# A change to a kernel

A Trainium2 kernel in raw Bass. Each change is traced through the code before it is run; then its result is given, and at the end why.

## The inputs

From the reference program:

~~~python
kernel_name = 'mk_gps_d2_gnn_r8_24d7ae'
~~~

The reference program's inputs, by name, type and shape:

~~~text
x: float32 [1250, 768]
src: int32 [40000]
dst: int32 [40000]
edge_weight: float32 [40000]
L0_gnn_W1: float32 [768, 768]
L0_gnn_a_src1: float32 [8, 96]
L0_gnn_a_dst1: float32 [8, 96]
L0_gnn_b1: float32 [768]
L0_gnn_W2: float32 [768, 768]
L0_gnn_a_src2: float32 [1, 768]
L0_gnn_a_dst2: float32 [1, 768]
L0_gnn_b2: float32 [768]
L0_mix_W_qkv: float32 [2304, 768]
L0_mix_W_proj: float32 [768, 768]
L0_mix_b_proj: float32 [768]
L0_ffn_Wg: float32 [768, 8]
L0_ffn_W1: float32 [8, 768, 384]
L0_ffn_b1: float32 [8, 384]
L0_ffn_W2: float32 [8, 384, 768]
L0_ffn_b2: float32 [8, 768]
L1_gnn_Wd: float32 [768, 24]
L1_gnn_bd: float32 [24]
L1_gnn_Wu: float32 [24, 768]
L1_gnn_bu: float32 [768]
L1_gnn_W1: float32 [768, 256]
L1_gnn_b1: float32 [256]
L1_gnn_W2: float32 [256, 768]
L1_gnn_b2: float32 [768]
L1_mix_w_qkv: float32 [768, 2304]
L1_mix_w_proj: float32 [768, 768]
L1_mix_ln_in_g: float32 [768]
L1_mix_ln_in_b: float32 [768]
L1_mix_ln_out_g: float32 [768]
L1_mix_ln_out_b: float32 [768]
L1_ffn_w1: float32 [256, 768, 16]
L1_ffn_w2: float32 [768, 256, 16]
~~~

## The kernel

This version passes the check below. Parts that the changes do not touch are left out, as marked.

~~~python
from contextlib import ExitStack
import concourse.bass as bass
from concourse import mybir
ALU = mybir.AluOpType
ACT = mybir.ActivationFunctionType
AXX = mybir.AxisListType.X
F32 = mybir.dt.float32
I32 = mybir.dt.int32
BF16 = mybir.dt.bfloat16
FP16 = mybir.dt.float16
STAGE = 99
NODES, D, EDGES = 1250, 768, 40000
P = 128
TILE = 125
NT = NODES // TILE
KT = D // P
HALF = D // 2
HEADS, HC = 8, D // 8
FH, FD = 12, 64
EXP, DF = 8, 384
# ... lines 21 to 25 left out
SPLINE_H = 8.0 / 13.0
FAR = -1.0e30
COLS = [(0, 312), (624, 313)]
ET = -(-EDGES // P)
WIN = 32
NB = 40
NODES_P = WIN * NB
TB = EDGES * WIN // NODES // P
PRE = 4
SPREAD = 16
CHUNKS = -(-ET // SPREAD)
ECOLS = PRE + 3 * P
KINDS = 4
RING = 8
# ... lines 40 to 45 stand in the diff
        packets[key] = len(packets)
    def piece(*key):
        pieces[key] = len(pieces)
        return key
    def used(*keys):
        for k in keys:
            last[k] = len(packets) - 1
    def transposes(s):
        for i in range(NT):
            packet("T", s, i)
# ... lines 56 to 89 left out
            packet("agg", h - 1)
    transposes("x2")
    token_major("h2", ("gW2", 0), ("gW2", 1))
    packet("srow2", 0)
    packet("srow2", 1)
    for w in range(2):
        packet("drow2", w, 0)
# ... lines 97 to 118 stand in the diff
        packet("ad", n)
    for k in range(KT):
        for n in range(2):
            packet("ah", k, n)
    w = piece("cW1")
    for i in range(NT):
        packet("cg", i)
# ... lines 126 to 153 left out
def build(nc: bass.Bass, A, out):
    packets, pieces, last = make_plan()
    with ExitStack() as ctx:
        def sem(name):
            return ctx.enter_context(nc.semaphore(name))
        R_ACC, R_XT, R_CT, R_AA, R_H, R_WS = 7680, 7500, 7680, 12800, 7760, 7680
        arena = ctx.enter_context(nc.sbuf_tensor("arena", [P, R_ACC + R_XT + R_CT + R_AA + R_H + R_WS], F32))
        small = ctx.enter_context(nc.sbuf_tensor("small", [P, 2080], F32))
        ps = ctx.enter_context(nc.psum_tensor("ps", [P, 4, 1024], F32))
# ... lines 163 to 165 left out
        xt_r = region(R_ACC, R_XT)
        ct_r = region(R_ACC + R_XT, R_CT)
        aa_r = region(R_ACC + R_XT + R_CT, R_AA)
        h_r = region(R_ACC + R_XT + R_CT + R_AA, R_H)
        ws_r = region(R_ACC + R_XT + R_CT + R_AA + R_H, R_WS)
        acc = acc_r.rearrange("p (t d) -> p t d", t=NT)[0:TILE]
        xT = xt_r[:, 0:KT * NODES].rearrange("p (k n) -> p k n", k=KT)
        H = h_r[0:TILE, 0:NT * D].rearrange("p (t d) -> p t d", t=NT)
# ... lines 174 to 178 left out
        ident = cut(128)
# ... lines 180 to 183 left out
        stdv = cut(NT)[0:TILE]
# ... lines 185 to 192 left out
        rz = cut(NT)[0:TILE]
# ... lines 194 to 198 left out
        eb1 = cut(EXP * 3).rearrange("p (e f) -> p e f", e=EXP)
# ... lines 200 to 204 left out
        onesc = cut(1)
        eo = [0]
# ... lines 207 to 220 left out
        zero16 = ecut(256).bitcast(BF16)
# ... lines 222 to 225 left out
        WA = aa_r[0:TILE, :].rearrange("p (t n) -> p t n", t=NT)
# ... lines 227 to 234 left out
        H769 = h_r[0:TILE, 0:NT * (D + 1)].rearrange("p (t c) -> p t c", t=NT)
        negA = aa_r[0:TILE, 0:6250].bitcast(BF16).rearrange("p (t n) -> p t n", t=NT)
        negX = xt_r[0:TILE, 0:6250].bitcast(BF16).rearrange("p (t n) -> p t n", t=NT)
        dummy = aa_r[0:TILE, 6300:6300 + 625].bitcast(BF16)
        arow = aa_r[0:TILE, 7000:7000 + 2 * D].rearrange("p (w d) -> p w d", w=2)
        prod = aa_r[0:TILE, 8560:8560 + 2 * D].rearrange("p (w d) -> p w d", w=2)
        srow = aa_r[0:TILE, 10200:10200 + 2500].rearrange("p (b n) -> p b n", b=2)
# ... lines 242 to 256 stand in the diff
        wd = ws_r[:, 4700:4700 + KT * RANK].rearrange("p (k r) -> p k r", k=KT)
        G1 = xt_r[0:TILE, 0:NT * HID].rearrange("p (t c) -> p t c", t=NT)
        G2 = xt_r[0:TILE, 2560:2560 + NT * HID].rearrange("p (t c) -> p t c", t=NT)
        agT = ct_r[:, 2560:2560 + 2 * NODES].rearrange("p (k n) -> p k n", k=2)
        gtmp = ct_r[0:TILE, 0:NT * HID].rearrange("p (t c) -> p t c", t=NT)
        hin = aa_r[0:TILE, 0:NT * D].rearrange("p (t d) -> p t d", t=NT)
        vK = aa_r[0:TILE, 0:NT * D].rearrange("p (t d) -> p t d", t=NT)
# ... lines 264 to 274 left out
        wslot = [ws_r[:, 2304 * n:2304 * n + 2304] for n in range(3)]
# ... lines 276 to 286 left out
        packet_ready = sem("packet_ready")
# ... lines 288 to 293 left out
        def ev(name):
            if name not in events:
                events[name] = sem("ev_" + name)
            return events[name]
        def slot(g):
            return ps[:, g % 4, :]
# ... lines 300 to 305 left out
        def banks(g, w):
            return slot(g).rearrange("p (b n) -> p b n", b=2)[:, :, 0:w]
        class Tally:
            def __init__(self, engine, semaphore):
                self.engine, self.semaphore, self.n = engine, semaphore, 0
            def step(self, ins):
                ins.then_inc(self.semaphore, 1)
                self.n += 1
                return ins
            def settle(self):
                self.engine.wait_ge(self.semaphore, self.n)
        def take(engine, *key):
            g = packets[key]
            engine.wait_ge(packet_ready, g + 1)
            return g
        def give(ins, g):
            ins.then_inc(slot_free[g % 4], 1)
        def gone(engine, *key):
            g = packets[key]
            for q in range(max(0, g - 3), g + 1):
                engine.wait_ge(slot_free[q % 4], q // 4 + 1)
        def emptied(engine, *key):
            g = packets[key]
            engine.wait_ge(slot_free[g % 4], g // 4 + 1)
        block = ctx.enter_context(nc.Block())
        @block.sync
        def _(sp):
            def load(dst, src, name):
                sp.dma_start(dst, src, allow_slow_non_contiguous=(name == "cols")).then_inc(ev(name), 16)
            sp.wait_ge(ev("raw_filled"), 1)
            for a, t in enumerate((A["src"], A["dst"], A["edge_weight"])):
                t = t.bitcast(F32) if a < 2 else t
                full = t[0:2 * P * P].rearrange("(r p e) -> p r e", r=2, p=P)
# ... lines 339 to 348 left out
            def square(t, lo):
                return t[:, lo:lo + HALF].rearrange("(k p) n -> p k n", p=P)
# ... lines 351 to 353 left out
                  "vWp": (A["L1_mix_w_proj"], 0)}
            order = sorted(pieces, key=pieces.get)
            def send(key):
                n = pieces[key]
                if n >= 3:
                    sp.wait_ge(packet_ready, last[order[n - 3]] + 1)
                name = key[0]
# ... lines 361 to 371 stand in the diff
                elif name == "cW2":
# ... lines 373 to 379 stand in the diff
            sp.wait_ge(ev("rowb_used"), 1)
            load(rowb[0:TILE], A["L0_gnn_b2"].partition_broadcast(TILE), "rowb")
            sp.wait_ge(ev("mo_done"), 1)
            load(arow[:, 0, :], A["L0_gnn_a_src1"].rearrange("h c -> (h c)").partition_broadcast(TILE), "arow")
            load(arow[:, 1, :], A["L0_gnn_a_dst1"].rearrange("h c -> (h c)").partition_broadcast(TILE), "arow")
            for key in order[8:10]:
                send(key)
            sp.wait_ge(ev("rowb_used"), 2)
            load(rowb[0:TILE], A["L0_gnn_b1"].partition_broadcast(TILE), "rowb")
            sp.wait_ge(ev("neg_done"), 1)
            sp.dma_start(A["spill_n"], negA).then_inc(ev("spill"), 16)
            sp.wait_ge(packet_ready, packets["T", "x2", NT - 1] + 1)
            for key in order[10:12]:
                send(key)
            load(arow[:, 0, :], A["L0_gnn_a_src2"].rearrange("h c -> (h c)").partition_broadcast(TILE), "arow")
            load(arow[:, 1, :], A["L0_gnn_a_dst2"].rearrange("h c -> (h c)").partition_broadcast(TILE), "arow")
# ... lines 396 to 412 stand in the diff
            for key in (("cW1",), ("cW2",)):
                send(key)
            sp.wait_ge(ev("rowb_used"), 4)
            load(rowb[0:TILE], A["L1_gnn_b2"].partition_broadcast(TILE), "rowb")
            for key in order:
                if key[0] in ("vWk", "vWv", "vWq", "vWp"):
# ... lines 419 to 422 left out
            for key in order:
                if key[0] == "kW1":
                    n = pieces[key]
                    if n >= 3:
                        if order[n - 3][0] == "kW1":
                            c, b = order[n - 3][1:]
                            sp.wait_ge(ev("s1_mm"), c * NCP + b * 8 + 8)
                        else:
                            sp.wait_ge(packet_ready, last[order[n - 3]] + 1)
# ... lines 432 to 436 left out
                    if key == ("kW1", 0, 0):
                        sp.wait_ge(packet_ready, packets["T", "x4", NT - 1] + 1)
# ... lines 439 to 441 left out
            sp.wait_ge(ev("s1_mm"), (KT - 1) * NCP)
            for q in (2, 3, 4):
                lone(q)
            sp.wait_ge(ev("basis"), KT * NCP)
# ... lines 446 to 449 left out
            sp.wait_ge(packet_ready, packets["s1", 1, 1] + 1)
# ... lines 451 to 453 left out
            for i in range(NT):
                sp.wait_ge(ev("final"), i + 1)
                sp.dma_start(outv[:, i, :], acc[:, i, :]).then_inc(ev("out"), 16)
            sp.wait_ge(ev("out"), 16 * NT)
        @block.gpsimd
        def _(pool):
# ... lines 460 to 464 left out
            pool.memset(onesc, 1.0).then_inc(ev("raw_filled"), 1)
            own.step(pool.affine_select(out=ident, in_=ident, compare_op=ALU.not_equal, fill=1.0, base=0,
                                        pattern=[[-1, P]], channel_multiplier=1))
            own.settle()
            own.step(pool.tensor_copy(ident16, ident))
            own.step(pool.iota(iota_src, [[1, NODES]], base=0, channel_multiplier=0,
                               allow_small_or_imprecise_dtypes=True))
            own.step(pool.iota(iota_b, [[1, WIN]], base=0, channel_multiplier=0,
                               allow_small_or_imprecise_dtypes=True))
            own.step(pool.iota(hi_row[:, 0:376], [[WIN, 47], [0, 8]], base=WIN, channel_multiplier=0,
                               allow_small_or_imprecise_dtypes=True))
            own.step(pool.iota(centre, [[-2, NCP]], base=15, channel_multiplier=0,
                               allow_small_or_imprecise_dtypes=True))
# ... lines 478 to 481 left out
            pool.tensor_scalar(centre, centre, 0.5, 0.0, ALU.mult, ALU.add).then_inc(ev("consts"), 1)
# ... lines 483 to 489 left out
            def unstage(b, par, done):
# ... lines 491 to 494 left out
                pool.tensor_tensor(k[:, :, 3, :], k[:, :, 3, :], k[:, :, 2, :], ALU.add).then_inc(ev("unst_b"), 1)
                pool.wait_ge(ev("unst_b"), done + 1)
                pool.wait_ge(ev("unst_a"), done + 1)
                pool.tensor_tensor(WA[:, :, c], k[:, :, 3, :], k[:, :, 1, :], ALU.add).then_inc(ev("unstaged"), 1)
            with pool.Fori(0, NB // 2) as bp:
                for par in range(2):
                    unstage(bp * 2 + par, par, bp * 2 + par)
            pool.wait_ge(ev("unstaged"), NB + 2)
            for i in range(NT):
                own.step(pool.tensor_tensor(WA[:, i, i * TILE:i * TILE + TILE], WA[:, i, i * TILE:i * TILE + TILE],
# ... lines 505 to 510 stand in the diff
                g = packets[key]
                if g >= 4:
                    pe.wait_ge(slot_free[g % 4], g // 4)
                return g
            def ready(ins):
                ins.then_inc(packet_ready, 1)
            def weights(*key):
                n = pieces[key]
                pe.wait_ge(piece_in[n % 3], arrived(n))
                return wslot[n % 3]
            pe.wait_ge(ev("consts"), 1)
# ... lines 522 to 527 left out
            pe.matmul(ps[0:1, 3, 0:1], flagf[:, 0:1], onesc, start=True, stop=True).then_inc(ev("flag_sum"), 1)
# ... lines 529 to 540 left out
            def open_block(par, b):
                pe.wait_ge(ev("staged"), b + 1)
                for q in range(3):
                    pe.matmul(ps[0:TILE, 2 * par + q // 2, 512 * (q % 2):512 * (q % 2) + (512 if q < 2 else 256)],
                              zero16[:, 0:TILE], zero16[:, 0:512 if q < 2 else 256], start=True, stop=False,
                              skip_group_check=True)
# ... lines 547 to 564 left out
            def transposes(s, src, event):
                for i in range(NT):
                    pe.wait_ge(ev(event), i + 1)
                    g = take_slot("T", s, i)
                    for k in range(KT):
                        o = slot(g)[:, 512 * (k // 3) + TILE * (k % 3):512 * (k // 3) + TILE * (k % 3) + TILE]
                        mm = pe.transpose(o, src[:, i, k * P:k * P + P], ident[0:TILE, 0:TILE])
                    ready(mm)
# ... lines 573 to 583 left out
            def columns(g, n, rows, terms):
                lo, w = COLS[n]
                for b in range(2):
                    for t, (stat, mov) in enumerate(terms):
                        mm = pe.matmul(slot(g)[0:rows, 512 * b:512 * b + w], stat,
                                       mov[:, lo + b * w:lo + b * w + w],
                                       start=(t == 0), stop=(t == len(terms) - 1))
                return mm
# ... lines 592 to 668 left out
            broadcast_row([("drow2", 0, 0), ("drow2", 0, 1)], lambda i: gD1[:, i, 0:1])
            broadcast_row([("drow2", 1, 0), ("drow2", 1, 1)], lambda i: gD2[:, i, 0:1])
            pe.wait_ge(ev("A_in"), HEADS * NT + NT)
            for j in range(NT):
                g = take_slot("agg2", j)
                for b, (lo, w) in enumerate(((0, 385), (385, 384))):
                    for i in range(NT):
# ... lines 676 to 689 stand in the diff
                g = take_slot("cwT", n)
                for i in range(5):
                    mm = pe.transpose(slot(g)[0:EXP, 512 * (i // 4) + TILE * (i % 4):512 * (i // 4) + TILE * (i % 4) + TILE],
                                      cw[:, 5 * n + i, :], ident[0:TILE, 0:TILE])
                ready(mm)
            gone(pe, "cwT", 1)
            for i in range(NT):
                g = take_slot("eb", i)
                for b in range(2):
# ... lines 699 to 723 stand in the diff
                    mm = pe.matmul(slot(g)[0:TILE, j:j + 1], WA[:, i, j * TILE:j * TILE + TILE], onesc[0:TILE],
                                   start=(i == 0), stop=(i == NT - 1))
            ready(mm)
            pe.wait_ge(ev("wd"), 32)
            for n in range(2):
                g = take_slot("ad", n)
                ready(columns(g, n, RANK, [(wd[:, k, :], xT[:, k, :]) for k in range(KT)]))
# ... lines 731 to 784 left out
            for f in range(KT * NCP):
# ... lines 786 to 789 left out
                for o in range(2):
                    for n in range(2):
                        g = packets["s1", o, n]
                        lo, wd_ = COLS[n]
# ... lines 794 to 815 left out
        def _(act):
            own = Tally(act, act_step)
            def leave(g, dst, src, func=ACT.Copy, **kw):
                give(act.activation(dst, src, func, **kw), g)
            act.wait_ge(ev("flag"), 1)
            flag = act.value_load(flagi[0:1, 0:1], min_val=0, max_val=EDGES)
            def stage_block(par, b, tiles):
                act.wait_ge(ev("unstaged"), b + 1)
                act.wait_ge(ev("tiles_done"), (b + 1) * tiles + CREDIT)
                src = ps[0:TILE, 2 * par:2 * par + 2, :].rearrange("p s n -> p (s n)")[:, 0:NT * P]
# ... lines 826 to 836 left out
            def root():
                norms[0] += 1
                act.wait_ge(ev("var"), norms[0])
                act.activation(stdv, stdv, ACT.Sqrt).then_inc(ev("std"), 1)
            def transposed(s):
                for i in range(NT):
                    g = take(act, "T", s, i)
                    dst = xT[:, :, i * TILE:i * TILE + TILE].rearrange("p (b k) n -> p b k n", b=2)
                    leave(g, dst, banks(g, 375).rearrange("p b (k n) -> p b k n", k=3))
            def rows(dst, *keys):
                g = take(act, *keys[0])
                leave(g, dst[:, 0:1000].rearrange("p (b n) -> p b n", b=2), banks(g, 500)[0:TILE])
# ... lines 849 to 854 stand in the diff
                g = take(act, "mk", i)
                if i >= 2:
                    gone(act, "mk", i - 2)
                act.activation(tE[0:TILE, i % 2, 0:D].rearrange("p (b n) -> p b n", b=2),
                               banks(g, HALF)[0:TILE], ACT.Exp).then_inc(ev("exp_in"), 1)
            for i in range(NT):
                g = take(act, "mv", i)
# ... lines 862 to 922 left out
                exponentials(HEADS * NT + i, i, 0, drow[:, 0], None)
            root()
            transposed("xf")
            act.wait_ge(ev("pshift"), 1)
            act.activation(pr, pr, ACT.Exp).then_inc(ev("pexp"), 1)
            for n in range(2):
# ... lines 929 to 942 stand in the diff
            act.activation(dinv, dinv, ACT.Sqrt).then_inc(ev("deg_root"), 1)
            for n in range(2):
                g = take(act, "ad", n)
                lo, w = COLS[n]
                leave(g, uT[:, lo:lo + 2 * w].rearrange("p (b n) -> p b n", b=2), banks(g, w)[0:RANK],
                      ACT.Relu, bias=bd_c[0:RANK])
            for f in range(2):
                for n in range(2):
                    g = take(act, "cb", f, n)
                    lo, w = COLS[n]
# ... lines 953 to 972 left out
            act.wait_ge(ev("consts"), 1)
            for q in range(KT * 4):
# ... lines 975 to 984 left out
                act.activation(kb_[e], kv_[e], ACT.Relu, bias=onesc, scale=-1.0).then_inc(ev("dist"), 1)
# ... lines 986 to 990 left out
            for n in range(2):
                g = take(act, "s1", 0, n)
                lo, w = COLS[n]
# ... lines 994 to 996 left out
            for i in range(NT):
                if i >= 1:
                    act.wait_ge(ev("basis2"), 4 * i)
                for r in range(4):
                    own.step(act.activation(ts[:, 250 * r:250 * r + 250].rearrange("p (c n) -> p c n", c=2),
                                            h1T[:, :, i * TILE:i * TILE + TILE], ACT.Identity,
                                            bias=centre[:, 6 + r:7 + r], scale=1.0 / SPLINE_H))
# ... lines 1004 to 1010 left out
                act.activation(tb, tv, ACT.Relu, bias=onesc, scale=-1.0).then_inc(ev("dist2"), 1)
# ... lines 1012 to 1017 left out
        def _(dve):
            own = Tally(dve, dve_step)
            def chain(ins):
                own.step(ins)
                own.settle()
# ... lines 1023 to 1038 left out
            dve.wait_ge(ev("consts"), 1)
            lo, hi = PRE, PRE + ET
# ... lines 1041 to 1045 left out
            dve.tensor_reduce(flagf[:, 0:1], viol[:, lo:hi], AXX, ALU.add).then_inc(ev("viol"), 1)
# ... lines 1047 to 1050 left out
            def destinations(par, col, count, free, b):
# ... lines 1052 to 1058 left out
                for k in range(3):
                    ins = dve.tensor_tensor(oh_dst[:, par, :, 1 + k, :], oh_dst[:, par, :, 0, :],
# ... lines 1061 to 1063 left out
            def sources(col, tile0):
                for u in range(SPREAD):
                    dve.wait_ge(ev("tiles_done"), tile0 + (u + 1 - RING + CREDIT))
                    dve.tensor_scalar(oh_src[:, u % RING, :], iota_src, src_c[:, bass.ds(col + u, 1)], None,
                                      ALU.is_equal).then_inc(ev("src_hot"), 1)
            def next_block():
                dve.tensor_scalar(iota_b, iota_b, float(WIN), None, ALU.add).then_inc(ev("next_block"), 1)
# ... lines 1071 to 1087 left out
            def layer_norm(s, src, dst):
# ... lines 1089 to 1095 left out
                dve.tensor_scalar(stdv, mv[:, :, 1], LN_EPS, None, ALU.add).then_inc(ev("var"), 1)
# ... lines 1097 to 1099 left out
                for i in range(NT):
                    dve.tensor_scalar(dst[:, i, :], src[:, i, :], mv[:, i, 0:1], rstd[:, i:i + 1],
                                      ALU.subtract, ALU.mult).then_inc(ev("ln_" + s), 1)
            def two(a):
                return a.rearrange("p (b n) -> p b n", b=2)
            def add_packet(i, *key, scalar=1.0):
                g = take(dve, *key)
                give(dve.scalar_tensor_tensor(out=two(acc[:, i, :]), in0=banks(g, HALF)[0:TILE], scalar=scalar,
                                              in1=two(acc[:, i, :]), op0=ALU.mult, op1=ALU.add), g)
# ... lines 1109 to 1147 left out
            dve.tensor_copy(rz, stdv).then_inc(ev("P_in"), 1)
            for p in range(KT):
                for n in range(2):
                    lo, w = COLS[n]
                    g = take(dve, "mq", p, n)
                    feature_map(g, tE[:, n, 0:2 * w], qT[:, p % 2, lo:lo + 2 * w])
                for n in range(2):
                    lo, w = COLS[n]
# ... lines 1156 to 1169 left out
            dve.tensor_copy(rz, stdv).then_inc(ev("mo_done"), 1)
            attn = [0]
            def logits(hv, nh):
# ... lines 1173 to 1182 left out
                dve.tensor_scalar(alS2[:, :, 0:nh], alS[:, :, 0:nh], SPAN, None, ALU.mult).then_inc(ev("al"), 1)
            def shifts(nh):
# ... lines 1185 to 1191 left out
                dve.scalar_tensor_tensor(out=gD2[:, :, 0:nh], in0=d, scalar=SPAN, in1=m, op0=ALU.mult,
                                         op1=ALU.subtract).then_inc(ev("gD"), 1)
# ... lines 1194 to 1197 left out
            def weigh(n, i):
                dve.wait_ge(ev("E_in"), n + 1)
                chain(dve.tensor_tensor(AT[:, i, :], AT[:, i, :], e2[:, n % 2, :], ALU.max))
                dve.scalar_tensor_tensor(out=AT[:, i, :], in0=AT[:, i, :], scalar=1.0, in1=CT[:, i, 0:NODES],
                                         op0=ALU.min, op1=ALU.mult).then_inc(ev("A_in"), 1)
# ... lines 1203 to 1206 left out
            for j in range(NT):
                for q in range(3):
                    g = take(dve, "neg", j, q)
                    n = 4 if q < 2 else 2
                    src = slot(g)[0:TILE, 0:252].bitcast(FP16).rearrange("p (i n) -> p i n", i=4)[:, 0:n, 0:TILE]
                    dst = negA[:, j, 500 * q:500 * q + TILE * n].rearrange("p (i n) -> p i n", i=n)
                    give(dve.tensor_scalar(dst, src, 0.0, FAR, ALU.is_equal, ALU.mult), g)
            gone(dve, "neg", NT - 1, 2)
            dve.tensor_copy(rz, stdv).then_inc(ev("neg_done"), 1)
            for h in range(HEADS):
# ... lines 1217 to 1220 left out
                dve.tensor_copy(rz, stdv).then_inc(ev("smx"), 1)
            shifts(HEADS)
            def aggregate(h):
# ... lines 1224 to 1228 left out
                for b in range(2):
                    ins = dve.tensor_tensor(O[:, 5 * b:5 * b + 5, h * HC:h * HC + HC], v[:, b, :, 0:HC],
# ... lines 1231 to 1243 left out
            for i in range(NT):
                dve.tensor_tensor(O[:, i, :], O[:, i, :], rowb[0:TILE], ALU.add).then_inc(ev("elu_b"), 1)
            dve.wait_ge(ev("elu_b"), NT)
            dve.tensor_copy(rz, stdv).then_inc(ev("rowb_used"), 1)
            for i in range(NT):
                dve.wait_ge(ev("elu_e"), i + 1)
                chain(dve.tensor_scalar(O[:, i, :], O[:, i, :], 0.0, -1.0, ALU.max, ALU.add))
                dve.scalar_tensor_tensor(out=O[:, i, :], in0=aa_r[0:TILE, D * (i % 2):D * (i % 2) + D], scalar=1.0,
                                         in1=O[:, i, :], op0=ALU.min, op1=ALU.add).then_inc(ev("ln_x2"), 1)
# ... lines 1253 to 1263 left out
            for j in range(NT):
# ... lines 1265 to 1267 left out
                chain(dve.reciprocal(rz[:, j:j + 1], rz[:, j:j + 1]))
                own.step(dve.scalar_tensor_tensor(out=acc[:, j, 0:385], in0=slot(g)[0:TILE, 0:385],
                                                  scalar=rz[:, j:j + 1], in1=acc[:, j, 0:385],
                                                  op0=ALU.mult, op1=ALU.add))
                give(dve.scalar_tensor_tensor(out=acc[:, j, 385:D], in0=slot(g)[0:TILE, 512:512 + 383],
                                              scalar=rz[:, j:j + 1], in1=acc[:, j, 385:D],
                                              op0=ALU.mult, op1=ALU.add), g)
# ... lines 1275 to 1283 stand in the diff
            dve.wait_ge(ev("pexp"), 1)
            chain(dve.tensor_reduce(rsum, pr, AXX, ALU.add))
            chain(dve.reciprocal(rsum, rsum))
            chain(dve.tensor_tensor(pr, pr, rsum.unsqueeze(2).broadcast_to([TILE, NT, EXP]), ALU.mult))
            chain(dve.memset(rank, 0.0))
            for e in range(EXP):
                for lo, hi, op in ((0, e, ALU.is_gt), (e + 1, EXP, ALU.is_ge)):
                    if lo < hi:
                        o = cmpb[:, :, lo:hi]
# ... lines 1293 to 1311 stand in the diff
            gone(dve, "deg")
            dve.tensor_copy(rz, dinv).then_inc(ev("deg_in"), 1)
            dve.wait_ge(ev("deg_root"), 1)
            chain(dve.reciprocal(dinv, dinv))
            dve.wait_ge(ev("cols"), 16 * 7)
            for k in range(KT):
                for n in range(2):
                    g = take(dve, "ah", k, n)
                    lo, w = COLS[n]
# ... lines 1321 to 1335 left out
            dve.tensor_copy(rz, dinv).then_inc(ev("rowb_used"), 1)
# ... lines 1337 to 1369 left out
            def fold(q):
                dve.wait_ge(ev("dist"), q + 1)
                dve.tensor_scalar(kv_[q % 2], kv_[q % 2], 2.0, -2.0, ALU.min, ALU.add).then_inc(ev("pieces2"), 1)
            def vacant(f):
                before = {0: 5, 1: 5, 2: 2, 3: 3}[f % 4]
                if f - before >= 0:
                    dve.wait_ge(ev("s1_mm"), f - before + 1)
# ... lines 1377 to 1381 left out
            for q in range(KT * 4):
# ... lines 1383 to 1391 left out
                masked(feat[place(f)], x, (r - 5.5) * SPLINE_H, ALU.is_lt, pulse).then_inc(ev("basis"), 1)
                vacant(f + 1)
                masked(feat[place(f + 1)], x, (r + 2.5) * SPLINE_H, ALU.is_ge, pulse).then_inc(ev("basis"), 1)
# ... lines 1395 to 1400 left out
                masked(feat[place(f + 2)], x, (r - 1.5) * SPLINE_H, ALU.is_lt, inner).then_inc(ev("basis"), 1)
                dve.wait_ge(ev("basis"), f + 3)
                masked(inner, x, (r - 1.5) * SPLINE_H, ALU.is_ge, inner).then_inc(ev("basis"), 1)
            for n in range(2):
                g = take(dve, "s1", 1, n)
                lo, w = COLS[n]
                give(dve.tensor_scalar(two(h1T[:, 1, lo:lo + 2 * w]), banks(g, w), -1.0 / 6.0, None, ALU.mult), g)
            def finish(i):
# ... lines 1409 to 1411 left out
                dve.tensor_copy(rz, dinv).then_inc(ev("final"), 1)
            for i in range(NT):
                fs = tfeat[i % 2]
                dve.wait_ge(ev("dist2"), i + 1)
                dve.tensor_scalar(tv, tv, 2.0, -2.0, ALU.min, ALU.add).then_inc(ev("pieces3"), 1)
# ... lines 1417 to 1423 left out
                masked(fs[0], ts, -4.0, ALU.is_lt, tnq).then_inc(ev("basis2"), 1)
                masked(fs[1], ts, 4.0, ALU.is_ge, tnq).then_inc(ev("basis2"), 1)
                chain(masked(fs[3], tw, 4.0, ALU.is_lt, tnq))
                masked(fs[2], ts, 0.0, ALU.is_lt, fs[3]).then_inc(ev("basis2"), 1)
                dve.wait_ge(ev("basis2"), 4 * i + 3)
                masked(fs[3], ts, 0.0, ALU.is_ge, fs[3]).then_inc(ev("basis2"), 1)
# ... lines 1430 to 1439 left out
def kernel(**inputs):
# ... lines 1441 to 1445 left out
    arrays, A = {}, {}
# ... lines 1447 to 1449 left out
    for n, a in laid.items():
        arrays[f"in_{n}_dram"] = a
        A[n] = nc.dram_tensor(f"in_{n}_dram", a.shape, _mybir.dt.from_np(a.dtype), kind="ExternalInput").ap()
    A["spill_w"] = nc.dram_tensor("spill_w", (TILE, NT, NODES_P), F32).ap()
    A["spill_n"] = nc.dram_tensor("spill_n", (TILE, NT, NODES), BF16).ap()
# ... lines 1455 to 1458 left out
~~~

## The check

Each version is built for the chip and then run in the instruction-level simulator with its race detector on. The run must end, and the outputs must be finite and agree with the reference within bounds. A version can fail by a data race, a semaphore race, a deadlock, NaN or inf, wrong values, a read of memory that it has not written, or a refusal by the build. The simulator fills memory that was never written with NaN and refuses most reads of bytes that still belong to an earlier tile.

## Change 1, to the kernel above

~~~diff
--- before.py
+++ after.py
@@ -40,6 +40,9 @@
 CREDIT = 32
 FRING = 6
 ORDER = (0, 3, 1, 2)
+TAU = 256
+NTAU = (2 * NODES + EXP * (TAU - 1)) // TAU
+FULL = -(-NODES // TAU)
 def make_plan():
     packets, pieces, last = {}, {}, {}
     def packet(*key):
@@ -97,22 +100,26 @@
         packet("drow2", w, 1)
     for j in range(NT):
         packet("agg2", j)
-    transposes("xf")
-    packet("logit")
+    for i in range(NT):
+        packet("T", "xf", i)
+        if i >= 1:
+            packet("logit", i - 1)
+    packet("logit", NT - 1)
+    packet("prefix")
     packet("cwT", 0)
     packet("cwT", 1)
     for i in range(NT):
         packet("eb", i)
-    for e in range(EXP):
-        w = piece("eW1", e)
+    packet("sT", 0, 0)
+    packet("sT", 0, 1)
+    for t in range(NTAU):
         for f in range(3):
-            for n in range(2):
-                packet("eh", e, f, n)
-        used(w)
-        w = piece("eW2", e)
-        for i in range(NT):
-            packet("eo", e, i)
-        used(w)
+            packet("sh", t, f)
+        if t + 1 < NTAU:
+            packet("sT", t + 1, 0)
+            packet("sT", t + 1, 1)
+        for h in range(2):
+            packet("so", t, h)
     transposes("x3")
     packet("deg")
     for n in range(2):
@@ -242,15 +249,45 @@
         drow = xt_r[0:TILE, 0:5000].rearrange("p (b w n) -> p b w n", b=2, w=2)
         e2 = xt_r[0:TILE, 5000:7500].rearrange("p (b n) -> p b n", b=2)
         O = ws_r[0:TILE, 0:NT * D].rearrange("p (t d) -> p t d", t=NT)
-        hT = aa_r[:, 0:7500].rearrange("p (b f n) -> p b f n", b=2, f=3)
-        wg = aa_r[:, 7600:7648].rearrange("p (k e) -> p k e", k=KT)
-        pr = aa_r[0:TILE, 7700:7780].rearrange("p (t e) -> p t e", t=NT)
-        rank = aa_r[0:TILE, 7780:7860].rearrange("p (t e) -> p t e", t=NT)
-        cmpb = aa_r[0:TILE, 7860:7940].rearrange("p (t e) -> p t e", t=NT)
-        cw = aa_r[0:TILE, 7940:8020].rearrange("p (t e) -> p t e", t=NT)
-        rsum = aa_r[0:TILE, 8020:8030]
-        cwT = aa_r[0:EXP, 8100:8100 + NODES]
-        eb2 = aa_r[0:EXP, 9400:9400 + D]
+        ro = [0]
+        def rcut(n):
+            ro[0] += n
+            assert ro[0] <= R_WS
+            return ws_r[:, ro[0] - n:ro[0]]
+        wg = rcut(KT * EXP).rearrange("p (k e) -> p k e", k=KT)
+        pr, rank, cmpb, cw, chosen, posf, ptmp = (rcut(NT * EXP)[0:TILE].rearrange("p (t e) -> p t e", t=NT)
+                                                  for _ in range(7))
+        rsum = rcut(NT)[0:TILE]
+        slotf = rcut(2 * NT)[0:TILE].rearrange("p (k t) -> p k t", k=2)
+        sloti = rcut(2 * NT)[0:TILE].bitcast(I32).rearrange("p (k t) -> p k t", k=2)
+        share = rcut(2 * NT)[0:TILE].rearrange("p (k t) -> p k t", k=2)
+        cwT = rcut(NODES)[0:EXP]
+        eb2 = rcut(D)[0:EXP]
+        before = rcut(P)
+        upto = rcut(EXP * EXP).rearrange("p (e f) -> p e f", e=EXP)
+        sizes = rcut(FULL)
+        taus = rcut(NTAU)
+        full = rcut(EXP * FULL).rearrange("p (e n) -> p e n", e=EXP)
+        ntau = rcut(EXP)
+        sums = rcut(EXP * EXP).rearrange("p (e f) -> p e f", e=EXP)
+        ends = rcut(EXP)
+        begin = rcut(EXP)
+        past = rcut(NTAU * (EXP + 1)).rearrange("p (t e) -> p t e", t=NTAU)
+        isexp = rcut(NTAU * EXP).rearrange("p (t e) -> p t e", t=NTAU)
+        btmp = rcut(NTAU * EXP).rearrange("p (t e) -> p t e", t=NTAU)
+        b1t = rcut(NTAU * 3).rearrange("p (t f) -> p t f", t=NTAU)
+        eidf = rcut(NTAU)
+        eidi = rcut(NTAU).bitcast(I32)
+        w1s = [aa_r[:, 2304 * n:2304 * n + 2304].rearrange("p (k n) -> p k n", k=KT) for n in range(2)]
+        w2s = [aa_r[:, 4608 + 2304 * n:6912 + 2304 * n].rearrange("p (k n) -> p k n", k=3) for n in range(2)]
+        xs2 = [aa_r[:, 9216 + 1536 * n:10752 + 1536 * n].rearrange("p (h d) -> p h d", h=2) for n in range(2)]
+        xsT = [ct_r[:, 1536 * n:1536 * n + 1536].rearrange("p (k n) -> p k n", k=KT) for n in range(2)]
+        hTt = [ct_r[:, 3072 + 768 * n:3840 + 768 * n].rearrange("p (f n) -> p f n", f=3) for n in range(2)]
+        yb = [ct_r[:, 4608 + D * n:4608 + D * n + D] for n in range(3)]
+        back = [[H[:, t, :] for t in range(NT)],
+                [xt_r[0:TILE, D * t:D * t + D] for t in range(NT - 1)] + [ct_r[0:TILE, 6912:6912 + D]]]
+        xs_d = nc.dram_tensor("xs_rows", (NTAU * TAU, D), F32).ap()
+        y_d = nc.dram_tensor("y_rows", (NTAU * TAU, D), F32).ap()
         haT = ct_r[:, 0:KT * NODES].rearrange("p (k n) -> p k n", k=KT)
         uT = ws_r[0:RANK, 6000:6000 + NODES]
         wu = ws_r[0:RANK, 5000:5000 + D]
@@ -361,11 +398,6 @@
                 if name in WT:
                     t, lo = WT[name]
                     dst, src = wslot[n % 3].rearrange("p (k n) -> p k n", k=KT), square(t, lo + HALF * key[1])
-                elif name == "eW1":
-                    dst, src = wslot[n % 3].rearrange("p (k n) -> p k n", k=KT), square(A["L0_ffn_W1"][key[1]], 0)
-                elif name == "eW2":
-                    dst = wslot[n % 3].rearrange("p (k n) -> p k n", k=3)
-                    src = A["L0_ffn_W2"][key[1]].rearrange("(k p) n -> p k n", p=P)
                 elif name == "cW1":
                     dst = wslot[n % 3][:, 0:KT * HID].rearrange("p (k n) -> p k n", k=KT)
                     src = A["L1_gnn_W1"].rearrange("(k p) n -> p k n", p=P)
@@ -373,7 +405,11 @@
                     dst = wslot[n % 3][:, 0:2 * D].rearrange("p (k n) -> p k n", k=2)
                     src = A["L1_gnn_W2"].rearrange("(k p) n -> p k n", p=P)
                 sp.dma_start(dst, src).then_inc(piece_in[n % 3], 16)
+            sp.wait_ge(ev("consts"), 1)
+            load(xs_d.rearrange("(p q) (c n) -> p (q c) n", p=P, c=3),
+                 zero16.bitcast(F32).unsqueeze(1).broadcast_to([P, 3 * NTAU * TAU // P, 256]), "xs_zero")
             sp.wait_ge(ev("adj_all"), 1)
+            sp.wait_ge(ev("xs_zero"), 16)
             sp.dma_start(A["spill_w"], WA).then_inc(ev("spill"), 16)
             for key in order[0:8]:
                 send(key)
@@ -396,17 +432,38 @@
             sp.wait_ge(packet_ready, packets["h2", NT - 1] + 1)
             sp.wait_ge(ev("spill"), 32)
             load(negX, A["spill_n"], "neg_back")
-            sp.wait_ge(packet_ready, packets["agg2", NT - 1] + 1)
             load(wg, A["L0_ffn_Wg"].rearrange("(k p) e -> p k e", p=P), "wg")
             load(eb2, A["L0_ffn_b2"], "wg")
-            ffn = [k for k in order if k[0] in ("eW1", "eW2")]
-            for key in ffn:
-                send(key)
-            sp.wait_ge(packet_ready, packets["eo", EXP - 1, NT - 1] + 1)
+            sp.wait_ge(packet_ready, packets["agg2", NT - 1] + 1)
+            def expert(t):
+                e = sp.value_load(eidi[0:1, t:t + 1], min_val=0, max_val=EXP - 1)
+                if t >= 2:
+                    sp.wait_ge(packet_ready, packets["sh", t - 2, 2] + 1)
+                sp.dma_start(w1s[t % 2], A["L0_ffn_W1"][bass.ds(e, 1)].rearrange("e (k p) n -> p (e k) n", p=P))\
+                    .then_inc(ev(f"w1_{t % 2}"), 16)
+                if t >= 2:
+                    sp.wait_ge(packet_ready, packets["so", t - 2, 1] + 1)
+                sp.dma_start(w2s[t % 2], A["L0_ffn_W2"][bass.ds(e, 1)].rearrange("e (k p) n -> p (e k) n", p=P))\
+                    .then_inc(ev(f"w2_{t % 2}"), 16)
+            def dispatched(t):
+                if t >= 2:
+                    sp.wait_ge(packet_ready, packets["sT", t - 2, 1] + 1)
+                sp.dma_start(xs2[t % 2], xs_d[t * TAU:t * TAU + TAU].rearrange("(h p) d -> p h d", p=P))\
+                    .then_inc(ev(f"xs_{t % 2}"), 16)
+            sp.wait_ge(ev("map"), 1)
+            expert(0)
+            sp.wait_ge(ev("scattered"), 16 * 2 * NT)
+            dispatched(0)
+            dispatched(1)
+            for t in range(1, NTAU):
+                expert(t)
+                if t + 1 < NTAU:
+                    dispatched(t + 1)
+            sp.wait_ge(packet_ready, packets["so", NTAU - 1, 1] + 1)
             load(wd, A["L1_gnn_Wd"].rearrange("(k p) r -> p k r", p=P), "wd")
             load(wu, A["L1_gnn_Wu"], "wd")
-            gone(sp, "eo", EXP - 1, NT - 1)
-            load(WA, A["spill_w"], "wa_back")
+            load(WA[0:120], A["spill_w"][0:120], "wa_back")
+            load(WA[120:TILE], A["spill_w"][120:TILE], "wa_back")
             sp.wait_ge(ev("rowb_used"), 3)
             load(rowb[0:TILE, 0:HID], A["L1_gnn_b1"].partition_broadcast(TILE), "rowb")
             sp.wait_ge(packet_ready, packets["ah", KT - 1, 1] + 1)
@@ -505,6 +562,36 @@
                                             ident[0:TILE, 0:TILE], ALU.add))
             own.settle()
             pool.memset(flagf[0:1, 2:3], 0.0).then_inc(ev("adj_all"), 1)
+            pool.wait_ge(packet_ready, packets["h2", NT - 1] + 1)
+            own.step(pool.memset(before, 1.0))
+            own.step(pool.memset(upto, 1.0))
+            own.step(pool.iota(sizes, [[TAU, FULL]], base=0, channel_multiplier=0,
+                               allow_small_or_imprecise_dtypes=True))
+            own.step(pool.iota(taus, [[1, NTAU]], base=0, channel_multiplier=0,
+                               allow_small_or_imprecise_dtypes=True))
+            own.step(pool.memset(past[:, :, 0:1], 1.0))
+            own.settle()
+            own.step(pool.affine_select(out=before, in_=before, compare_op=ALU.is_gt, fill=0.0, base=0,
+                                        pattern=[[1, P]], channel_multiplier=-1))
+            own.settle()
+            pool.affine_select(out=upto, in_=upto, compare_op=ALU.is_ge, fill=0.0, base=0,
+                               pattern=[[1, EXP], [-1, EXP]], channel_multiplier=0).then_inc(ev("tables"), 1)
+            pool.wait_ge(ev("slots"), 1)
+            pool.wait_ge(ev("ln_xf"), NT)
+            for t in range(NT):
+                for k in range(2):
+                    pool.indirect_dma_start(out=xs_d, out_offset=bass.IndirectOffsetOnAxis(ap=sloti[:, k, t:t + 1], axis=0),
+                                            in_=H[:, t, :], in_offset=None).then_inc(ev("scattered"), 16)
+            for n in range(2 * NTAU):
+                emptied(pool, "so", n // 2, n % 2)
+                pool.dma_start(y_d[n * P:n * P + P], yb[n % 3]).then_inc(ev(f"y_out{n % 3}"), 16)
+            for q in range(3):
+                pool.wait_ge(ev(f"y_out{q}"), 16 * len(range(q, 2 * NTAU, 3)))
+            for t in range(NT):
+                for k in range(2):
+                    pool.indirect_dma_start(out=back[k][t], out_offset=None, in_=y_d,
+                                            in_offset=bass.IndirectOffsetOnAxis(ap=sloti[:, k, t:t + 1], axis=0))\
+                        .then_inc(ev(f"back{t}"), 16)
         @block.tensor
         def _(pe):
             def take_slot(*key):
@@ -676,14 +763,36 @@
                         mm = pe.matmul(slot(g)[0:TILE, 512 * b:512 * b + w], AT[:, i, j * TILE:j * TILE + TILE],
                                        H769[:, i, lo:lo + w], start=(i == 0), stop=(i == NT - 1))
                 ready(mm)
-            transposes("xf", H, "ln_xf")
-            gone(pe, "T", "xf", NT - 1)
+            def logit(i):
+                emptied(pe, "T", "xf", i)
+                g = take_slot("logit", i)
+                for k in range(KT):
+                    mm = pe.matmul(slot(g)[0:TILE, 0:EXP], xT[:, k, i * TILE:i * TILE + TILE], wg[:, k, :],
+                                   start=(k == 0), stop=(k == KT - 1))
+                ready(mm)
             pe.wait_ge(ev("wg"), 32)
-            g = take_slot("logit")
-            for i in range(NT):
+            for i in range(NT):
+                pe.wait_ge(ev("ln_xf"), i + 1)
+                g = take_slot("T", "xf", i)
                 for k in range(KT):
-                    mm = pe.matmul(slot(g)[0:TILE, 8 * i:8 * i + 8], xT[:, k, i * TILE:i * TILE + TILE], wg[:, k, :],
-                                   start=(k == 0), stop=(k == KT - 1))
+                    o = slot(g)[:, 512 * (k // 3) + TILE * (k % 3):512 * (k // 3) + TILE * (k % 3) + TILE]
+                    mm = pe.transpose(o, H[:, i, k * P:k * P + P], ident[0:TILE, 0:TILE])
+                ready(mm)
+                if i >= 1:
+                    logit(i - 1)
+            logit(NT - 1)
+            pe.wait_ge(ev("tables"), 1)
+            pe.wait_ge(ev("chosen"), 1)
+            g = take_slot("prefix")
+            ones = onesc[0:TILE].broadcast_to([TILE, P])
+            pe.matmul(slot(g)[0:TILE, 0:NT * EXP], before[0:TILE, 0:TILE], chosen.rearrange("p t e -> p (t e)"),
+                      start=True, stop=False, skip_group_check=True)
+            for i in range(NT - 1):
+                pe.matmul(slot(g)[0:TILE, EXP * (i + 1):EXP * NT], ones[:, 0:TILE],
+                          chosen[:, i:i + 1, :].broadcast_to([TILE, NT - 1 - i, EXP]),
+                          start=False, stop=(i == NT - 2), skip_group_check=True)
+            for i in range(NT):
+                mm = pe.matmul(slot(g)[:, 512:512 + EXP], ones, chosen[:, i, :], start=(i == 0), stop=(i == NT - 1))
             ready(mm)
             pe.wait_ge(ev("cw"), 1)
             for n in range(2):
@@ -699,25 +808,40 @@
                     mm = pe.matmul(slot(g)[0:TILE, 512 * b:512 * b + HALF], cwT[:, i * TILE:i * TILE + TILE],
                                    eb2[:, b * HALF:b * HALF + HALF], start=True, stop=True)
                 ready(mm)
-            for e in range(EXP):
-                w = weights("eW1", e).rearrange("p (k n) -> p k n", k=KT)
+            def turned(t):
+                pe.wait_ge(ev(f"xs_{t % 2}"), 16 * (t // 2 + 1))
+                for h in range(2):
+                    g = take_slot("sT", t, h)
+                    for k in range(KT):
+                        mm = pe.transpose(slot(g)[:, 512 * (k // 3) + P * (k % 3):512 * (k // 3) + P * (k % 3) + P],
+                                          xs2[t % 2][:, h, k * P:k * P + P], ident)
+                    ready(mm)
+            turned(0)
+            for t in range(NTAU):
+                pe.wait_ge(ev(f"w1_{t % 2}"), 16 * (t // 2 + 1))
+                emptied(pe, "sT", t, 0)
+                emptied(pe, "sT", t, 1)
                 for f in range(3):
-                    for n in range(2):
-                        g = take_slot("eh", e, f, n)
-                        ready(columns(g, n, P, [(w[:, k, f * P:f * P + P], xT[:, k, :]) for k in range(KT)]))
-                w = weights("eW2", e).rearrange("p (k n) -> p k n", k=3)
-                gone(pe, "eh", e, 2, 1)
-                for i in range(NT):
-                    g = take_slot("eo", e, i)
+                    g = take_slot("sh", t, f)
+                    for k in range(KT):
+                        mm = pe.matmul(slot(g)[:, 0:TAU], w1s[t % 2][:, k, f * P:f * P + P], xsT[t % 2][:, k, :],
+                                       start=(k == 0), stop=(k == KT - 1))
+                    ready(mm)
+                if t + 1 < NTAU:
+                    turned(t + 1)
+                pe.wait_ge(ev(f"w2_{t % 2}"), 16 * (t // 2 + 1))
+                for f in range(3):
+                    emptied(pe, "sh", t, f)
+                for h in range(2):
+                    g = take_slot("so", t, h)
                     for b in range(2):
                         for f in range(3):
-                            mm = pe.matmul(slot(g)[0:TILE, 512 * b:512 * b + HALF],
-                                           hT[:, e % 2, f, i * TILE:i * TILE + TILE],
-                                           w[:, f, b * HALF:b * HALF + HALF], start=(f == 0), stop=(f == 2))
+                            mm = pe.matmul(slot(g)[:, 512 * b:512 * b + HALF], hTt[t % 2][:, f, h * P:h * P + P],
+                                           w2s[t % 2][:, f, b * HALF:b * HALF + HALF], start=(f == 0), stop=(f == 2))
                     ready(mm)
             transposes("x3", H, "ln_x3")
             gone(pe, "T", "x3", NT - 1)
-            pe.wait_ge(ev("wa_back"), 16)
+            pe.wait_ge(ev("wa_back"), 32)
             g = take_slot("deg")
             for j in range(NT):
                 for i in range(NT):
@@ -849,6 +973,7 @@
                 g = take(act, *keys[1])
                 leave(g, dst[:, 1000:1250], slot(g)[0:TILE, 0:250])
             root()
+            act.wait_ge(ev("xs_zero"), 16)
             transposed("xn")
             act.wait_ge(ev("spill"), 16)
             for i in range(NT):
@@ -929,14 +1054,19 @@
                 g = take(act, "cwT", n)
                 own.step(act.activation(cwT[:, 625 * n:625 * n + 500], slot(g)[0:EXP, 0:500], ACT.Copy))
                 leave(g, cwT[:, 625 * n + 500:625 * n + 625], slot(g)[0:EXP, 512:637])
-            act.wait_ge(ev("cols"), 16 * 7)
-            for e in range(EXP):
+            def turned(t):
+                for h in range(2):
+                    g = take(act, "sT", t, h)
+                    leave(g, xsT[t % 2][:, :, h * P:h * P + P].rearrange("p (b k) n -> p b k n", b=2),
+                          banks(g, HALF).rearrange("p b (k n) -> p b k n", k=3))
+            turned(0)
+            act.wait_ge(ev("b1t"), 1)
+            for t in range(NTAU):
                 for f in range(3):
-                    for n in range(2):
-                        g = take(act, "eh", e, f, n)
-                        lo, w = COLS[n]
-                        leave(g, hT[:, e % 2, f, lo:lo + 2 * w].rearrange("p (b n) -> p b n", b=2), banks(g, w),
-                              ACT.Relu, bias=eb1[:, e, f:f + 1])
+                    g = take(act, "sh", t, f)
+                    leave(g, hTt[t % 2][:, f, :], slot(g)[:, 0:TAU], ACT.Relu, bias=b1t[:, t, f:f + 1])
+                if t + 1 < NTAU:
+                    turned(t + 1)
             root()
             transposed("x3")
             act.wait_ge(ev("deg_in"), 1)
@@ -1275,9 +1405,10 @@
             gone(dve, "agg2", NT - 1)
             own.settle()
             layer_norm("xf", acc, H)
-            g = take(dve, "logit")
-            give(dve.tensor_copy(pr, slot(g)[0:TILE, 0:80].rearrange("p (t e) -> p t e", t=NT)), g)
-            gone(dve, "logit")
+            for i in range(NT):
+                g = take(dve, "logit", i)
+                give(dve.tensor_copy(pr[:, i, :], slot(g)[0:TILE, 0:EXP]), g)
+            gone(dve, "logit", NT - 1)
             chain(dve.tensor_reduce(rsum, pr, AXX, ALU.max))
             dve.tensor_tensor(pr, pr, rsum.unsqueeze(2).broadcast_to([TILE, NT, EXP]), ALU.subtract)\
                .then_inc(ev("pshift"), 1)
@@ -1293,19 +1424,57 @@
                         chain(dve.tensor_tensor(o, pr[:, :, e:e + 1].broadcast_to([TILE, NT, hi - lo]),
                                                 pr[:, :, lo:hi], op))
                         chain(dve.tensor_tensor(rank[:, :, lo:hi], rank[:, :, lo:hi], o, ALU.add))
+            dve.tensor_scalar(chosen, rank, 1.5, None, ALU.is_lt).then_inc(ev("chosen"), 1)
             chain(dve.scalar_tensor_tensor(out=cw, in0=rank, scalar=1.5, in1=pr, op0=ALU.is_lt, op1=ALU.mult))
             chain(dve.tensor_reduce(rsum, cw, AXX, ALU.add))
             chain(dve.reciprocal(rsum, rsum))
             dve.tensor_tensor(cw, cw, rsum.unsqueeze(2).broadcast_to([TILE, NT, EXP]), ALU.mult)\
                .then_inc(ev("cw"), 1)
-            dve.wait_ge(ev("cw"), 1)
+            g = take(dve, "prefix")
+            counts = slot(g)[:, 512:512 + EXP]
+            chain(dve.tensor_tensor(full, counts.unsqueeze(2).broadcast_to([P, EXP, FULL]),
+                                    sizes.unsqueeze(1).broadcast_to([P, EXP, FULL]), ALU.is_gt))
+            chain(dve.tensor_reduce(ntau, full, AXX, ALU.add))
+            chain(dve.tensor_tensor(sums, ntau.unsqueeze(1).broadcast_to([P, EXP, EXP]), upto, ALU.mult))
+            chain(dve.tensor_reduce(ends, sums, AXX, ALU.add))
+            chain(dve.tensor_tensor(begin, ends, ntau, ALU.subtract))
+            give(dve.scalar_tensor_tensor(out=posf, in0=begin[0:TILE].unsqueeze(1).broadcast_to([TILE, NT, EXP]),
+                                          scalar=float(TAU), in1=slot(g)[0:TILE, 0:NT * EXP].rearrange("p (t e) -> p t e", t=NT),
+                                          op0=ALU.mult, op1=ALU.add), g)
+            gone(dve, "prefix")
+            for k in range(2):
+                chain(dve.scalar_tensor_tensor(out=ptmp, in0=rank, scalar=float(k), in1=posf, op0=ALU.is_equal,
+                                               op1=ALU.mult))
+                chain(dve.tensor_reduce(slotf[:, k, :], ptmp, AXX, ALU.add))
+            dve.tensor_copy(sloti, slotf).then_inc(ev("slots"), 1)
+            chain(dve.tensor_tensor(past[:, :, 1:EXP + 1], ends.unsqueeze(1).broadcast_to([P, NTAU, EXP]),
+                                    taus.unsqueeze(2).broadcast_to([P, NTAU, EXP]), ALU.is_le))
+            chain(dve.tensor_reduce(eidf, past[:, :, 1:EXP + 1], AXX, ALU.add))
+            chain(dve.tensor_scalar(eidf, eidf, EXP - 1.0, None, ALU.min))
+            dve.tensor_copy(eidi, eidf).then_inc(ev("map"), 1)
+            chain(dve.tensor_tensor(isexp, past[:, :, 0:EXP], past[:, :, 1:EXP + 1], ALU.subtract))
+            dve.wait_ge(ev("cols"), 16 * 7)
+            for f in range(3):
+                chain(dve.tensor_tensor(btmp, isexp, eb1[:, :, f].unsqueeze(1).broadcast_to([P, NTAU, EXP]), ALU.mult))
+                chain(dve.tensor_reduce(b1t[:, :, f], btmp, AXX, ALU.add))
+            for k in range(2):
+                chain(dve.scalar_tensor_tensor(out=ptmp, in0=rank, scalar=float(k), in1=cw, op0=ALU.is_equal,
+                                               op1=ALU.mult))
+                chain(dve.tensor_reduce(share[:, k, :], ptmp, AXX, ALU.add))
+            dve.tensor_copy(rz, stdv).then_inc(ev("b1t"), 1)
             for i in range(NT):
                 add_packet(i, "eb", i)
+            for n in range(2 * NTAU):
+                g = take(dve, "so", n // 2, n % 2)
+                if n >= 3:
+                    dve.wait_ge(ev(f"y_out{n % 3}"), 16 * (n // 3))
+                give(dve.tensor_copy(two(yb[n % 3]), banks(g, HALF)), g)
             gone(dve, "eb", NT - 1)
-            for e in range(EXP):
-                for i in range(NT):
-                    add_packet(i, "eo", e, i, scalar=cw[:, i, e:e + 1])
-                gone(dve, "eo", e, NT - 1)
+            for t in range(NT):
+                dve.wait_ge(ev(f"back{t}"), 32)
+                for k in range(2):
+                    chain(dve.scalar_tensor_tensor(out=acc[:, t, :], in0=back[k][t], scalar=share[:, k, t:t + 1],
+                                                   in1=acc[:, t, :], op0=ALU.mult, op1=ALU.add))
             layer_norm("x3", acc, H)
             g = take(dve, "deg")
             give(dve.tensor_copy(dinv, slot(g)[0:TILE, 0:NT]), g)
~~~

### Trace

1. Inventory of the diff.
 - Constants: `TAU = 256`, `NTAU`, `FULL`.
 - Plan: `logit` interleaved with T xf; new packets `prefix`, `sT`, `sh`, `so`; 16 weight pieces removed.
 - Layout: `rcut` buffers in `ws_r`; `w1s`, `w2s`, `xs2` in `aa_r`; `xsT`, `hTt`, `yb` in `ct_r`; `back` in H, `xt_r` and `ct_r`; DRAM `xs_d`, `y_d`.
 - sync: `xs_zero`, `expert`, `dispatched`, `wa_back` split in two.
 - gpsimd: tables, scatters, y stores, gathers.
 - tensor: `logit`, `prefix`, `turned`, `sh`, `so`.
 - scalar: `xs_zero` wait, `turned`, `b1t` wait.
 - vector: routing arithmetic, `yb` copies, final combine.

2. Constants. NTAU = (2500 + 2040)//256 = 17; FULL = 5. The sum of ceil(c/256) over 8 experts with total 2500 is at most floor(4540/256) = 17. Each expert has at most 1250 tokens, hence 5 tiles, and `sizes` = 0..1024 covers that. `xs_d` has 4352 rows = 128*34; the zero DMA shape is [128, 102, 256], and 3*4352/128 = 102. It agrees.

3. Does `rcut` collide? Sum: 48+560+10+60+1250+768+128+64+5+17+40+8+64+16+153+136+136+51+34 = 3548 words. `wd` starts at 4700, `wu` at 5000, `uT` at 6000. O and wslots 1 and 2 (gW2) share the region; T x2 ends O's transposes, and sync and gpsimd both wait for packet `h2` NT-1, which ends gW2. Whether an omitted GNN line still reads O is not printed. `ws_r` closes on the printed lines.

4. Other regions. `aa_r`: xs2 ends at 12288 < 12800; the first expert load comes after `agg2` NT-1. `ct_r`: 3072, 4608, yb to 6912, then back[1][9] to 7680. `xt_r`: nine rows of 768 end at 6912 < 7500. No overlap inside any one.

5. Piece numbering: cW1 moves from 28 to 12 (slot 1 to 0), cW2 from 29 to 13 (slot 2 to 1). cW1 in ws 0.. overlays `share` and friends, but it is sent after `ah`, which follows ln_x3 and so the combine. The slot and count both come from n in `send` and `weights`. The `lone(q)` lines are partly omitted and decide nothing printed.

6. Zero source: `zero16` is ready after `consts`. Sync waits `xs_zero` 16 before the spill and piece loads; scalar waits before writing xT. The placement of `ecut` is omitted, so a vector write over it cannot be shown.

7. T xf and logit. At i=0 the tensor engine waits ln_xf 1 and transposes; at i=1 it transposes tile 1, then `logit(0)` waits `emptied` T xf 0; at i=9, logit(8), then logit(9). Vector drains logits only after the whole layer_norm: could that block? Vector needs no packet inside layer_norm, so the ring resumes. `gone` on logit 9 covers four slots and therefore every older packet.

8. Prefix. `before[p,j]` keeps 1 where j-p>0: lhsT of a strict prefix. The first matmul starts columns 0:80; matmul i adds tile i to columns 8(i+1):80 in the same bank and quadrants, bits set, so it accumulates. i=0 has 72 columns, i=8 has 8. Counts lie at 512, the slot's second bank, so its start clears nothing of the first. Output 128 partitions, contraction 125. Operand zero steps are reads along the free dimension.

9. Routing. `upto[e,f]`=1 for e>=f, ends inclusive, begin = ends-ntau, posf = 256*begin+prefix. One PSUM tensor input per vector instruction: the Trainium skill's PSUM page allows at most one. Ranks 0 and 1 pick one expert each. `past` column 0 is 1, so isexp is one-hot below the total and zero beyond; eid is clamped to 7. Chains settle most dependencies, and `gone` on `prefix` settles that of `posf`; `tables` reaches vector through the prefix packet.

10. Scatter. Gpsimd waits `slots` and ln_xf 10, issues 20 DMAs, and sync waits 320, the total of all. Rows are distinct, so the writes are disjoint; the DMA page warns that repeated indices lose data, and none repeat within one DMA. The zero DMA precedes through sync's wait and the piece chain.

11. Loads. t=0: xs_0 reaches 16. t=2: dispatched(2) waits sT(1-1,1), meaning tensor consumed xs_0=16; it then goes to 32. expert(2) waits sh(0,2), then so(0,1). t=16: xs_0, w1_0 and w2_0 reach 144 = 16*9. Never two in flight per semaphore.

12. Cycle? Sync before expert(2) needs sT(0,1), sh(0,2), so(0,1). Tensor reaches so(0) after turned(1), which needs dispatched(1), already issued. turned(2) needs dispatched(2), issued before expert(2). At t=16 tensor needs expert(16), waiting sh(14) and so(14). No cycle.

13. Double buffers. Scalar writes xsT[(t+1)%2] on sT(t+1), ready after sh(t-1); matmuls complete in program order by the TensorE page. hTt[t%2] is written on sh(t), after so(t-2). Tensor waits `emptied` for all sT and sh parts.

14. y stores. n=3 waits y_out0>=16; n=33 waits y_out0>=176. Final waits are 192, 176, 176 for 12, 11, 11 stores. Gpsimd issues n after `emptied`, so yb is landed. Gathers start with all of y_d stored.

15. Combine. back{t}>=32 covers both gathers. H was last read by T xf and by the scatters, completed through `scattered` before any `so`. `gone` on eb 9 settles acc; chains order the adds. layer_norm then writes H, and scalar writes xT after ln_x3.

16. Removed waits. Scalar's `cols` wait is replaced by `b1t`, which vector raises after its own `cols` wait, so `bd_c` is covered. `gone(sp, "eo"...)` goes; WA overwrites only buffers that the tensor engine reads, finished at so(16,1). wa_back is 32 on both sides.

17. Legality. Seventeen `value_load` calls on sync with register offsets: register pressure is not stated in the Trainium skill. W1 "(e k)" merges since six k steps equal one e step. Local names `full` in sync and `before` in `vacant` shadow locally only.

18. Weighing: no printed line yields a failure. The riskiest access is the dynamic scatter into `xs_d` and its reload, closed by `sp.wait_ge(ev("scattered"), 16 * 2 * NT)`. Residual risks are omitted overlays and builder limits; the forecast is a pass.

Verdict before the run: it passes the check (chance of passing: 78 in 100).

### Result

The version passed the check. It also gave the right result on a Trainium2 chip.

## Why change 1 passed

A near version failed with a semaphore race:

~~~text
SemaphoreRace: PE (I-5849) waits for semaphore $135 ev_wa_back >= 16, which can be met by SP (I-437) (incremented it to 16) and also by SP (I-438) (incremented it to 32): on hardware the wait may pass after either.
~~~

From that version to this one:

~~~diff
--- before.py
+++ after.py
@@ -842,5 +842,5 @@
             transposes("x3", H, "ln_x3")
             gone(pe, "T", "x3", NT - 1)
-            pe.wait_ge(ev("wa_back"), 16)
+            pe.wait_ge(ev("wa_back"), 32)
             g = take_slot("deg")
             for j in range(NT):
~~~

The place most easily broken is the split reload of `WA`. One DMA became two, `load(WA[0:120], ...)` and `load(WA[120:TILE], ...)`, both adding 16 to `ev("wa_back")`. The first `deg` matmuls read `WA` on all 125 partitions. The line that keeps this right is `pe.wait_ge(ev("wa_back"), 32)`: 32 is the sum of both loads, so it cannot be met until both have landed.

The near version differs only in that count, still 16. Its message names the PE wait `>= 16` and two SP increments, I-437 to 16 and I-438 to 32, and says the wait may pass after either. That is the rule the checker states. The Trainium skill's DMA page gives the same ground for the chip: DMAs from one engine need not complete in issue order, and two in flight on one semaphore can fill each other's count. So at 16 some partitions may still hold expert weights or token rows. That harm is likely; the near version on a chip is not run.

The new tile semaphores (`xs_`, `w1_`, `w2_`, `y_out`) avoid this by parity or modulo 3, with the earlier transfer consumed or waited for before the next starts. `scattered` and `back{t}` are waited at their full totals, 320 and 32.

The trace in hindsight. The forecast was right. Step 16 closes the near version's risk with "wa_back is 32 on both sides", but in a few words and without naming the race; step 18 ranks the scatter first instead. Steps 11, 12 and 14 recount correctly: 144 at t=16, and 192, 176, 176 for the stores.

Step 3 is false in "wslots 1 and 2 (gW2) share the region": `rcut` ends at word 3548, while wslot 2 starts at 4608; wslots 0 and 1 overlap it. Its close through packet `h2` still holds for slot 1.

Steps 3 and 6 rest partly on left-out lines (readers of O, the `ecut` placement), and step 7 on the unprinted part of layer_norm. The result settles those doubts and step 17's register question.

To carry over. When one DMA load is split into several that raise the same semaphore, and the later ones are ordered neither after the earlier ones nor after the wait, check that each consumer's wait was raised to the sum of all their increments, since a partial count names no particular transfer.
